# A change to a kernel

A Trainium2 kernel in raw Bass. Each change is traced through the code before it is run; then its result is given, and at the end why.

## The inputs

The reference program's inputs, by name, type and shape:

~~~text
L0_attn_x: float32 [2, 1024, 128]
L0_attn_Wq: float32 [128, 1024]
L0_attn_bq: float32 [1024]
L0_attn_Wkv: float32 [128, 256]
L0_attn_bkv: float32 [256]
L0_attn_Wo: float32 [1024, 128]
L0_ffn_router_w: float32 [128, 14]
L0_ffn_w1: float32 [14, 128, 256]
L0_ffn_b1: float32 [14, 256]
L0_ffn_w2: float32 [14, 256, 128]
L0_ffn_b2: float32 [14, 128]
L1_attn_W_in: float32 [128, 512]
L1_attn_W_delta: float32 [256, 256]
L1_attn_b_delta: float32 [256]
L1_attn_W_B: float32 [256, 16]
L1_attn_W_C: float32 [256, 16]
L1_attn_A_log: float32 [256, 16]
L1_attn_D_param: float32 [256]
L1_attn_W_out: float32 [256, 128]
L1_ffn_gate_w: float32 [8, 128]
L1_ffn_w1: float32 [8, 512, 128]
L1_ffn_w2: float32 [8, 128, 512]
~~~

## The kernel

This version passes the check below. Parts that the changes do not touch are left out, as marked.

~~~python
from contextlib import ExitStack
import numpy as np
import concourse.bass as bass
from concourse import mybir
ALU = mybir.AluOpType
ACT = mybir.ActivationFunctionType
F32 = mybir.dt.float32
BF16 = mybir.dt.bfloat16
F32R = mybir.dt.float32r
I32 = mybir.dt.int32
U32 = mybir.dt.uint32
AX_X = mybir.AxisListType.X
P = 128
B, T, D = 2, 1024, 128
NT = B * T // P
TB = T // P
BANK = 512
HEADS = 8
EPS = 1e-5
SCALE = float(D) ** -0.5
MASKED = -1e30
STATE = 16
INNER = 2
KEPT = 3e38
SHARED = 2
MOE = [(14, 1, 2), (8, 2, 4), (8, 2, 4)]
ROWS = [(0, NT), (0, TB), (TB, NT)]
# ... lines 28 to 34 stand in the diff
    k, m = np.arange(P)[:, None], np.arange(P)[None, :]
    parts = {
# ... lines 37 to 43 left out
    at, cols, where = 0, [], {}
# ... lines 45 to 58 left out
def build(nc, A, out, scratch):
    _, WHERE = small_constants()
    with ExitStack() as ctx:
        def sb(name, shape, dt=F32):
            return ctx.enter_context(nc.sbuf_tensor(name, shape, dt))
        def sem(name):
            return ctx.enter_context(nc.semaphore(name))
# ... lines 66 to 96 left out
        GA = sb("GA", [P, NT, D])
        w_in = sb("w_in", [P, 4 * D])
        w_dl = sb("w_dl", [P, 2, 2 * D])
        b_dl = sb("b_dl", [P, 2])
        w_bc = sb("w_bc", [P, 2, 32])
        a_lg = sb("a_lg", [P, 2, STATE])
        a_sc = sb("a_sc", [P, 2, STATE])
        d_par = sb("d_par", [P, 2])
        w_out = sb("w_out", [P, 2, D])
        bk = sb("bk", [P, 1])
        bq = sb("bq", [P, HEADS])
# ... lines 108 to 118 stand in the diff
            if dt != F32:
                a = a.bitcast(dt)
            if len(shape) == 2:
                a = a.rearrange("p (a b) -> p a b", a=shape[0])
            return a
        peT = room(0, [T])
# ... lines 125 to 128 left out
        QF = room(14 * KB, [BANK])
# ... lines 130 to 132 left out
        PT = room(29 * KB, [12, BANK])
# ... lines 134 to 145 left out
        BS = room(HEAD_END, [2, T])
        CS = room(HEAD_END + 8 * KB, [2, T])
        DL0 = room(HEAD_END + 16 * KB, [2, T])
        DU0 = room(HEAD_END + 24 * KB, [2, T])
        YA0 = room(HEAD_END + 32 * KB, [2, T])
        SR0 = room(HEAD_END + 40 * KB, [2, T])
        DA = room(HEAD_END + 48 * KB, [2, T])
        HS0 = room(HEAD_END + 56 * KB, [T])
        DB = room(HEAD_END + 60 * KB, [T])
        HC = room(HEAD_END + 64 * KB, [2, T])
        pickb = room(HEAD_END + 72 * KB, [16 * P]).bitcast(BF16).rearrange("p (r m) -> p r m", m=P)
        second_w = room(0, [8, 4 * P])
        UT1 = room(16 * KB, [2, T])
# ... lines 159 to 171 stand in the diff
        UTb, SRb, DLb, DUb, YAb = (BS, UT1), (SR0, SR1), (DL0, DL1), (DU0, DU1), (YA0, YA1)
        S1b = (DA, chunks(GA[:].rearrange("p t d -> p (t d)")))
        S2b = (room(HEAD_END + 56 * KB, [2, T]), chunks(XNT[:]))
# ... lines 175 to 177 left out
        PS = ctx.enter_context(nc.psum_tensor("PS", [P, 8, BANK], F32))
        def bank(k, n=BANK):
            return PS[:, k, 0:n]
# ... lines 181 to 195 left out
        s_lgr = sem("logits_read")
        s_kp = sem("keys_in_psum")
        s_ke = sem("keys_ready")
# ... lines 199 to 204 left out
        s_rkr = sem("ranks_read")
        s_slot = sem("slots_ready")
        s_eid = sem("tile_experts_ready")
# ... lines 208 to 210 left out
        s_qr = sem("query_left_psum")
        s_qh = sem("query_high_ready")
        s_qe = sem("query_ready")
        s_kf = sem("key_summed")
        s_kh = sem("key_high_ready")
        s_qk = sem("scores_ready")
        s_nm = sem("negmax_ready")
        s_ex = sem("probs_ready")
        s_tc = sem("probs_transposed")
        s_ed = sem("probsT_ready")
        s_pv = sem("head_out_in_psum")
        s_ue = sem("head_out_ready")
        s_ri = sem("inverse_sum_ready")
        s_wo = sem("projected_in_psum")
        s_we = sem("projected_added")
        s_mw = [sem(f"expert_weights{i}") for i in range(4)]
        s_mw2 = sem("second_matrices_loaded")
# ... lines 228 to 240 left out
        s_ue2 = sem("inner_ready")
        s_dp = sem("delta_in_psum")
        s_da1 = sem("delta_abs_ready")
        s_dr = sem("delta_psum_read")
        s_dw = sem("delta_one_plus_ready")
        s_dl = sem("delta_log_ready")
        s_du = sem("delta_u_ready")
        s_bp = sem("bc_rows_in_psum")
        s_r3 = sem("bc_split_ready")
# ... lines 250 to 260 left out
        s_bcc = sem("bc_rows_copied")
        s_bcd = sem("bc_rows_stored")
# ... lines 263 to 269 stand in the diff
        s_yp = sem("y_added_in_psum")
        s_yt = sem("y_gated")
# ... lines 272 to 282 left out
        def turned(pt, i, part, c):
            n, at = (i + 1, 0) if i < 4 else (4, 4) if part == 0 else (i - 3, 8)
# ... lines 285 to 296 stand in the diff
        def _(sp):
            def load_x(q):
                sp.dma_start(X[:, 4 * q:4 * q + 4, :],
                             A["x"].rearrange("b (t p) d -> p (b t) d", p=P)[:, 4 * q:4 * q + 4, :]
                             ).then_inc(s_x[q], 16)
            def load_wq(g, h, i, free):
                if free is not None:
                    sp.wait_ge(s_qp, free)
                sp.dma_start(wq[:, i, :], A["WqH"][h]).then_inc(s_wq[i], 16)
# ... lines 306 to 369 left out
            def first_expert_loads():
# ... lines 371 to 373 left out
                def group(p, s, first):
# ... lines 375 to 382 left out
                    for i in range(4):
                        e = sp.value_load(eid[0][0:1, bass.ds(4 * p + i, 1)], min_val=0, max_val=e_n - 1)
                        sp.dma_start(W4[s][:, i, :], A["w_0"][bass.ds(e, 1)].rearrange("o p n -> (o p) n")
                                     ).then_inc(s_mw[s], 16)
                for s in range(4):
                    group(s, s, True)
                with sp.Fori(1, QUADS // 4) as r:
# ... lines 390 to 398 stand in the diff
                        sp.wait_ge(s_mtp[1], p - 1)
                    sp.dma_start(MX1[:, 2 * s:2 * s + 2, :],
                                 xs[1][bass.ds(p * 2 * P, 2 * P), :].rearrange("(i p) d -> p i d", p=P)).then_inc(s_mx[1][s], 16)
                    if free:
                        sp.wait_ge(s_mhp[1], 2 * p - 2)
                    for i in range(2):
# ... lines 405 to 415 stand in the diff
                sp.wait_ge(s_eid, 3)
                sp.wait_ge(s_sc[2], 16 * TB * MOE[2][1])
                with sp.Fori(PAIRS // 2, PAIRS) as r:
# ... lines 419 to 430 left out
        def _(pool):
# ... lines 432 to 444 left out
            def query_low(g, hf):
                pool.wait_ge(s_qh, 2 * g + hf + 1)
                sl = slice(hf * BANK, (hf + 1) * BANK)
                nc.gpsimd.tensor_tensor(QL[:, sl], QF, QH[:, sl].bitcast(F32), ALU.subtract).then_inc(s_qe, 1)
            def attention_first():
                query_low(0, 0)
                for h in range(HEADS):
# ... lines 452 to 454 left out
                        pool.wait_ge(s_zf, 16 * zero_fills)
                    if h:
# ... lines 457 to 462 stand in the diff
                    pool.wait_ge(s_xy[c], 16 * n)
                else:
# ... lines 465 to 491 stand in the diff
            for t in range(TB):
                gather(0, 0, t, GA[:, t, :], s_g0[0])
# ... lines 494 to 504 left out
            def add(n, c, shared=True, first=False):
# ... lines 506 to 532 left out
        def _(act):
            def deviation(ph):
                act.wait_ge(s_var, ph + 1)
                r = slice((ph % 2) * TB, (ph % 2 + 1) * TB)
                nc.scalar.activation(lnt[:, 1, r], lnt[:, 0, r], ACT.Sqrt).then_inc(s_sd, 1)
            def take_transposed(ph):
                for q in range(2):
                    act.wait_ge(s_tp, 2 * ph + q + 1)
                    nc.scalar.copy(XNT[:, (2 * (ph % 2) + q) * BANK:(2 * (ph % 2) + q + 1) * BANK],
                                   bank(TURN_BANK[ph] + q)).then_inc(s_xnt, 1)
            def gate_exp(ph):
                act.wait_ge(s_ein, ph + 1)
                n = NT * MOE[0][0] if ph == 0 else TB
                src = rt[:, 0, 0:n] if ph == 0 else rs1[:, 5, 0:n]
                dst = rt[:, 1, 0:n] if ph == 0 else rs1[:, 6, 0:n]
                nc.scalar.activation(dst, src, ACT.Exp).then_inc(s_eout, 1)
            for ph in range(2):
                deviation(ph)
                take_transposed(ph)
            def keys_values(b):
# ... lines 553 to 560 stand in the diff
                nc.scalar.copy(OT[:, s, :], bank(6)).then_inc(s_ue, 1)
            def query_high(g, hf):
                act.wait_ge(s_qr, 2 * g + hf + 1)
                nc.scalar.copy(QH[:, hf * BANK:(hf + 1) * BANK], QF).then_inc(s_qh, 1)
            def keep_turned(g, i):
                for part in range(1 if i < 4 else 2):
                    c = i if i < 4 else 4 + 2 * (i - 4) + part
                    act.wait_ge(s_tc, 12 * g + c + 1)
                    dst, src = turned(PT, i, part, c)
                    nc.scalar.copy(dst, src).then_inc(s_ed, 1)
            def exps(g, i):
                act.wait_ge(s_nm, 8 * g + i + 1)
                nk = (i + 1) * P
                s = i % 2
# ... lines 575 to 590 stand in the diff
                        keep_turned(g - 1, 7)
                    if i == 4 and pending:
# ... lines 593 to 604 left out
            def attention_first():
                query_high(0, 0)
                head(0, False, True)
                with act.Fori(1, 7) as g:
                    head(g, True, True)
                head(7, True, False, True)
                out_evac(0, 15)
# ... lines 612 to 624 stand in the diff
                out_evac(1, 32)
            def experts_first():
# ... lines 627 to 648 left out
            def pair_in(p):
                act.wait_ge(s_mtp[1], p + 1)
                nc.scalar.copy(MXT1, PS[:, 4, 0:2 * P].rearrange("p (i n) -> p i n", i=2)).then_inc(s_mt[1], 1)
            def pair_out(p, s, times):
                act.wait_ge(s_myp[1], p)
                if times is not None:
                    act.wait_ge(s_mo[1][s], times)
                nc.scalar.copy(MY1[:, 2 * s:2 * s + 2, :], PS[:, 7, 0:2 * P].rearrange("p (i n) -> p i n", i=2)).then_inc(s_my[1], 1)
                act.wait_ge(s_my[1], p)
                act.dma_start(ys[1][bass.ds((p - 1) * 2 * P, 2 * P), :].rearrange("(i p) d -> p i d", p=P), MY1[:, 2 * s:2 * s + 2, :]
                              ).then_inc(s_mo[1][s], 16)
            def pair_hidden(p):
                for i in range(2):
                    act.wait_ge(s_mhp[1], 2 * p + i + 1)
                    nc.scalar.activation(MH1[:, 4 * i:4 * i + 4, :], bank(5 + i).rearrange("p (c n) -> p c n", n=P),
                                         ACT.Relu).then_inc(s_mh[1], 1)
            def inner(b):
                for q in range(8):
                    act.wait_ge(s_up, 8 * b + q + 1)
                    c, hf = q // 2, q % 2
                    dst = (UTb if c < 2 else SRb)[b][:, c % 2, hf * BANK:(hf + 1) * BANK]
                    nc.scalar.activation(dst, bank(INNER_BANKS[b][q % len(INNER_BANKS[b])]), ACT.Silu).then_inc(s_ue2, 1)
            def skip(b):
                act.wait_ge(s_ue2, 8 * b + 8)
                if b:
                    act.wait_ge(s_xdA, 2 * STATE)
                for c in range(2):
                    nc.scalar.activation(YAb[b][:, c, :], UTb[b][:, c, :], ACT.Identity, scale=d_par[:, c:c + 1]).then_inc(s_yi, 1)
            def step_sizes(b):
# ... lines 678 to 686 stand in the diff
                if b:
                    for c in range(2):
                        act.wait_ge(s_xy[c], 16 * STATE)
                nc.scalar.activation(S3b[b], S1b[b], ACT.Ln).then_inc(s_dl, 1)
# ... lines 691 to 698 left out
            def copy_c(n, free=True):
# ... lines 700 to 702 left out
                nc.scalar.copy(c_half, bank(3)).then_inc(s_cc, 1)
# ... lines 704 to 706 left out
            deviation(2)
            take_transposed(2)
            inner(0)
            skip(0)
# ... lines 711 to 740 stand in the diff
                pair_hidden(p + 1)
            for n in range(SHARED + 1):
                decay(n, n > 0)
                if n == SHARED:
# ... lines 745 to 757 left out
        def _(pe):
            mm = nc.tensor.matmul
# ... lines 760 to 766 left out
            def logits(ph):
                m = max(0, ph - 1)
                at, col = LOGIT_AT[m]
                e_n = MOE[m][0]
                pe.wait_ge(s_xnt, 2 * ph + 2)
                for t in range(TB * (ph % 2), TB * (ph % 2) + TB):
                    u = col + (t - ROWS[m][0]) * e_n
                    r = mm(PS[:, at, u:u + e_n], XNT[:, t * P:(t + 1) * P], wgate[min(m, 1)][:], start=True, stop=True)
                if ph:
                    r.then_inc(s_lg, 1)
            def ranks(m):
# ... lines 778 to 783 stand in the diff
            def keys_values(b):
                quads = (2 * b, 2 * b + 1)
                pe.wait_ge(s_xnt, 2 * b + 2)
                for q in quads:
                    mm(bank(KEY_BANK[q]), wkv[:, 0:D], XNT[:, q * BANK:(q + 1) * BANK], start=True, stop=True).then_inc(s_kp, 1)
                for q in quads:
                    if q == 3:
                        pe.wait_ge(s_kf, 5)
                    for t in range(4):
                        dst = PS[:, VALUE_BANK[q], t * D:(t + 1) * D]
# ... lines 794 to 810 left out
            def three(dst, a, b_, ra, rb, first):
                mm(dst, a[0][ra], b_[0][rb], start=first, stop=False, skip_group_check=True)
                mm(dst, a[0][ra], b_[1][rb], start=False, stop=False, skip_group_check=True)
                return mm(dst, a[1][ra], b_[0][rb], start=False, stop=True, skip_group_check=True)
            def scores(g, b, i, free):
                if free:
                    pe.wait_ge(s_ex, 8 * g + i - 1)
                nk = (i + 1) * P
                s = 2 * (i % 2)
# ... lines 820 to 826 stand in the diff
                pe.wait_ge(s_ex, 8 * g + i + 1)
                for part in range(1 if i < 4 else 2):
                    c = i if i < 4 else 4 + 2 * (i - 4) + part
                    if not (first and c < 2):
                        pe.wait_ge(s_ed, 12 * g + c - 1)
                    lo, hi = 4 * part, min(i + 1, 4 * part + 4)
# ... lines 833 to 836 left out
            def out_part(g, b, group, part, free=True):
# ... lines 838 to 845 left out
                for j in ((2 * part, 2 * part + 1) if group else (part,)):
                    lo = max(0, j - 4 * group) * P
                    r = mm(PS[:, 6, lo:BANK], V[:, j, :], PT[:, 4 * group + j, lo:BANK], start=j == 0, stop=True,
                           skip_group_check=True)
                if part == 3:
                    r.then_inc(s_pv, 1)
            def inner(b, steps=range(8)):
                banks = INNER_BANKS[b]
                for q in steps:
                    c, hf = q // 2, q % 2
                    if q >= len(banks):
                        pe.wait_ge(s_ue2, 8 * b + q - len(banks) + 1)
                    if q == 0:
                        pe.wait_ge(s_xnt, 6 + 2 * b)
                    mm(bank(banks[q % len(banks)]), w_in[:, c * P:(c + 1) * P],
                       XNT[:, b * T + hf * BANK:b * T + (hf + 1) * BANK], start=True, stop=True).then_inc(s_up, 1)
            def project(g, h, s):
                pe.wait_ge(s_ue, 2 * g + 1 + s)
                for t in range(4):
                    r = mm(PS[:, 7, t * P:(t + 1) * P], OT[:, s, t * P:(t + 1) * P],
# ... lines 866 to 872 stand in the diff
                        pe.wait_ge(s_lgr, b + 1)
# ... lines 874 to 880 stand in the diff
                        turn(g - 1, 7)
                    if pending and 1 <= i <= 4:
# ... lines 883 to 967 left out
            def turn_pair(p, s, times):
                pe.wait_ge(s_mx[1][s], 16 * times)
                if not (isinstance(p, int) and p == 0):
                    pe.wait_ge(s_mt[1], p)
# ... lines 972 to 978 stand in the diff
                pe.wait_ge(s_mw1[s], 32 * times)
                for i in range(2):
                    for c in range(4):
                        r = mm(PS[:, 5 + i, c * P:(c + 1) * P], mw1[:, 2 * s + i, c * P:(c + 1) * P], MXT1[:, i, :],
# ... lines 983 to 989 stand in the diff
                    for c in range(4):
                        r = mm(PS[:, 7, i * P:(i + 1) * P], MH1[:, 4 * i + c, :],
                               second_w[:, bass.ds(es[i], 1), c * P:(c + 1) * P].rearrange("p o m -> p (o m)"),
                               start=(c == 0), stop=(c == 3))
                r.then_inc(s_myp[1], 1)
            def step_sizes(b):
# ... lines 996 to 1006 stand in the diff
                               start=(k == 0), stop=(k == 1))
                r.then_inc(s_bp, 1)
# ... lines 1009 to 1011 left out
            pe.wait_ge(s_ke, 4)
# ... lines 1013 to 1025 left out
            def spread_b(n, free=True):
                if free:
                    pe.wait_ge(s_sn, 2 * n)
                spread_row(0, n).then_inc(s_b, 1)
            def spread_c(n, free=True, shared=True):
                if free:
                    pe.wait_ge(s_hc, 2 * n)
                    if shared:
                        pe.wait_ge(s_hp, n - SHARED)
                spread_row(2, n + STATE).then_inc(s_c, 1)
            def through_identity(src, c, first):
                for hf in range(2):
                    r = mm(bank(4 + 2 * c + hf), ident, src[:, c, hf * BANK:(hf + 1) * BANK], start=first, stop=True,
                           skip_group_check=True)
                return r
            def add_y(n, c, first=False):
                pe.wait_ge(s_hc, 2 * n + c + 1)
                if c == 1:
                    pe.wait_ge(s_hp, n + 1 - SHARED)
# ... lines 1045 to 1050 stand in the diff
                        for k in range(2):
# ... lines 1052 to 1092 stand in the diff
                spread_b(n + 1)
                add_y(n, 0, n is LATE)
                spread_c(n + 1)
                add_y(n, 1, n is LATE)
                if part_of_base is not None:
                    pe.wait_ge(s_ya, 2 * LATE - 1 + part_of_base)
# ... lines 1099 to 1108 left out
        def _(dve):
# ... lines 1110 to 1114 left out
            ts, tt = nc.vector.tensor_scalar, nc.vector.tensor_tensor
            stt, cp = nc.vector.scalar_tensor_tensor, nc.vector.tensor_copy
# ... lines 1117 to 1244 left out
            def keys_values(b):
                if b == 0:
                    dve.wait_ge(s_wat, 16 * 6)
                else:
                    dve.wait_ge(s_qe, 2 * HEADS)
                for q in (2 * b, 2 * b + 1):
                    dve.wait_ge(s_kp, q + 1)
                    sl = slice((q % 2) * BANK, (q % 2 + 1) * BANK)
# ... lines 1253 to 1258 stand in the diff
                    tt(KL[:, sl], QF, KH[:, sl].bitcast(F32), ALU.subtract).then_inc(s_ke, 1)
# ... lines 1260 to 1269 stand in the diff
                dve.wait_ge(s_qk, 8 * g + i + 1)
                s = i % 2
                sc = PS[:, 2 * s:2 * s + 2, :].rearrange("p a n -> p (a n)")
                nc.vector.tensor_reduce(nmax[:, i % 4:i % 4 + 1], sc[:, 0:(i + 1) * P], AX_X, ALU.max,
                                        negate=True).then_inc(s_nm, 1)
            def inverse(g, s):
                dve.wait_ge(s_ex, 8 * g + 4 + 4 * s)
# ... lines 1277 to 1287 left out
            def head(g, pending, follow, x_prev=True, beside=None, after={}):
# ... lines 1289 to 1313 left out
            def attention_first():
                batch[0] = 0
                q_evac(0, 0, True)
                head(0, False, True, beside=routing(0))
                head(1, True, True, False)
                with dve.Fori(2, 7) as gg:
# ... lines 1320 to 1335 stand in the diff
                nc.vector.tensor_tensor_scan(HS0, DA[:, c, :], drive, 0.0, ALU.mult, ALU.add).then_inc(s_xsn, 1)
            def first_c(n, c):
                dve.wait_ge(s_xcl[n % 2], 16 * (n // 2 + 1))
                dve.wait_ge(s_xsn, 2 * n + c + 1)
                if n:
# ... lines 1341 to 1351 stand in the diff
                sizes = step_parts(0)
                head(8, False, True, beside=routing(1), after={i + 1: (part,) for i, part in enumerate(sizes)})
# ... lines 1354 to 1367 stand in the diff
                    dve.wait_ge(s_mtp[0], p + 1)
                    cp(MXT[:, 4 * s:4 * s + 4, :], bank(s).rearrange("p (i n) -> p i n", n=P)).then_inc(s_mt[0], 1)
                def result(p, w, s, times):
                    dve.wait_ge(s_myp[0], p + 1)
                    if times is not None:
                        dve.wait_ge(s_mo[0][s], 16 * times)
                    tt(MY[:, 4 * s:4 * s + 4, :], bank(4).rearrange("p (i n) -> p i n", n=P),
                       W4[w][:, :, 4 * P + 2:4 * P + 2 + D], ALU.add).then_inc(s_my[0], 1)
# ... lines 1376 to 1398 left out
            def combine_second(b):
                for q in (2 * b, 2 * b + 1):
                    dve.wait_ge(s_g1[q], 16 * 8)
                    for k in range(2):
                        if k:
                            dve.wait_ge(s_gu, NT + 8 * q + 4)
                        for t in range(4):
                            x = X[:, 4 * q + t, :]
                            stt(x, G1b[q // 2][:, 8 * (q % 2) + 4 * k + t, :], wsel[1 + b][:, k, 4 * (q % 2) + t:4 * (q % 2) + t + 1], x,
                                ALU.mult, ALU.add).then_inc(s_gu, 1)
            def step_parts(b):
                w, e, ln, dl = S1b[b], S2b[b], S3b[b], DLb[b]
                def one_plus():
                    dve.wait_ge(s_da1, 5 * b + 5)
# ... lines 1413 to 1419 stand in the diff
                    link(tt(dl, dl, e, ALU.subtract))
                def more():
                    dve.wait_ge(s_dl, b + 1)
                    link(tt(dl, dl, ln, ALU.add))
                def times():
                    dve.wait_ge(s_ue2, 8 * b + 8)
# ... lines 1426 to 1447 left out
            def bc_parts():
                dve.wait_ge(s_bp, 2)
                dve.wait_ge(s_zf, 16 * zero_fills)
                bcr = PS[0:32, 0:2, :].rearrange("p a n -> p (a n)")
                rest, mid = S2b[1][0:32, 0, :], S2b[1][0:32, 1, 0:BANK].bitcast(BF16)
                link(cp(R3[0:32, :], bcr))
                link(tt(rest, bcr, R3[0:32, :], ALU.subtract))
                link(cp(mid, rest))
                link(cp(R3[32:64, :], mid))
                link(tt(rest, rest, mid, ALU.subtract))
                cp(R3[64:96, :], rest).then_inc(s_r3, 1)
# ... lines 1459 to 1489 left out
            def gated(b):
                for c in range(2):
                    if b:
                        dve.wait_ge(s_yp, 2 * (STATE - LATE) - 1 + c)
                        y = PS[:, 4 + 2 * c:6 + 2 * c, :].rearrange("p a n -> p (a n)")
                    else:
                        dve.wait_ge(s_xy[c], 16 * STATE)
                        y = YA0[:, c, :]
                    tt(SRb[b][:, c, :], y, SRb[b][:, c, :], ALU.mult).then_inc(s_yt, 1)
            def scan_out(b):
                for q in range(2):
                    dve.wait_ge(s_op, 2 * b + q + 1)
                    x = X[:, 8 * b + 4 * q:8 * b + 4 * q + 4, :].rearrange("p t d -> p (t d)")
                    tt(x, bank(OUT_BANK[b] + q), x, ALU.add).then_inc(s_oe, 1)
# ... lines 1504 to 1519 stand in the diff
            with dve.Fori(SHARED + 1, LATE) as n:
                state(n, True)
            state(LATE, True)
            with dve.Fori(LATE + 1, STATE) as n:
# ... lines 1524 to 1530 left out
def kernel(**inputs):
# ... lines 1532 to 1542 left out
    w_1 = np.concatenate([rows_of(get("L1_ffn_w1").transpose(0, 2, 1)), rows_of(get("L1_ffn_w2").transpose(0, 2, 1))], 2)
# ... lines 1544 to 1560 left out
    scratch = {
        "rows_in": [nc.dram_tensor(f"rows_in{m}", (n * P, D), F32, kind="Internal").ap() for m, n in enumerate(tiles)],
        "rows_out": [nc.dram_tensor(f"rows_out{m}", (n * P, D), F32, kind="Internal").ap() for m, n in enumerate(tiles)],
        "bc_rows": nc.dram_tensor("bc_rows", (32, T), F32, kind="Internal").ap(),
# ... lines 1565 to 1568 left out
~~~

## The check

Each version is built for the chip and then run in the instruction-level simulator with its race detector on. The run must end, and the outputs must be finite and agree with the reference within bounds. A version can fail by a data race, a semaphore race, a deadlock, NaN or inf, wrong values, a read of memory that it has not written, or a refusal by the build. The simulator fills memory that was never written with NaN and refuses most reads of bytes that still belong to an earlier tile.

## Change 1, to the kernel above

~~~diff
--- before.py
+++ after.py
@@ -28,7 +28,7 @@
 TILES = [4 * -(-(((t1 - t0) * P * k + e * (P - 1)) // P) // 4) for (e, k, _), (t0, t1) in zip(MOE, ROWS)]
 QUADS = TILES[0] // 4
 PAIRS = TILES[1] // 2
-AHEAD = 4
+AHEAD = 8
 LATE = (2 * PAIRS - AHEAD) // 2
 W_ROW = [2 * f * P + (2 + D if m == 0 else 0) for m, (_, _, f) in enumerate(MOE)]
 def small_constants():
@@ -108,11 +108,13 @@
         nmax = sb("nmax", [P, 4])
         rsum = sb("rsum", [P, TB])
         rinv = sb("rinv", [P, TB])
-        KH, KL = sb("KH", [P, T], F32R), sb("KL", [P, T], F32R)
-        QH, QL = sb("QH", [P, T], F32R), sb("QL", [P, T], F32R)
         KB = 256
         HEAD_END, MOE_END, END = 53 * KB, 90 * KB, 133 * KB
         ROOM = sb("ROOM", [P, END])
+        with ExitStack() as first_split:
+            KH, KL, QH, QL = (first_split.enter_context(nc.sbuf_tensor(n, [P, T], F32R)) for n in ("KH", "KL", "QH", "QL"))
+        LATER = sb("LATER", [P, 4 * T])
+        K1, Q1 = LATER[:, 0:T], LATER[:, T:2 * T]
         def room(at, shape, dt=F32):
             n = int(np.prod(shape))
             a = ROOM[:, at:at + n]
@@ -159,13 +161,12 @@
         SR1 = room(24 * KB, [2, T])
         DL1 = room(32 * KB, [2, T])
         DU1 = room(40 * KB, [2, T])
-        mw1 = room(HEAD_END, [4, 4 * P])
-        at = HEAD_END + 8 * KB
-        MX1 = room(at, [4, D])
-        MXT1 = room(at + 2 * KB, [2, P])
-        MY1 = room(at + 3 * KB, [4, D])
-        c_half = room(at + 5 * KB, [BANK])
-        MH1 = HS0.rearrange("p (i n) -> p i n", n=P)
+        mw1 = LATER[:, 2 * T:4 * T].rearrange("p (i n) -> p i n", i=4)
+        MH1 = K1.rearrange("p (i n) -> p i n", n=P)
+        MX1 = Q1[:, 0:BANK].rearrange("p (i n) -> p i n", n=D)
+        c_half = Q1[:, BANK:T]
+        MXT1 = room(48 * KB, [2, P])
+        MY1 = room(49 * KB, [4, D])
         HS = DU0
         YA1 = DL0
         chunks = lambda ap: ap.rearrange("p (c t) -> p c t", c=2)
@@ -263,7 +264,8 @@
         s_xbl = [sem(f"b_row_spread{i}") for i in range(2)]
         s_xcl = [sem(f"c_row_spread{i}") for i in range(2)]
         s_xdA = sem("first_decay_ready")
-        s_xdb = sem("first_drive_ready")
+        s_xdp = sem("first_low_drive_ready")
+        s_xdb = sem("first_high_drive_ready")
         s_xsn = sem("first_state_ready")
         s_xhc = sem("first_state_c_ready")
         s_xy = [sem(f"first_y_added{c}") for c in range(2)]
@@ -285,12 +287,12 @@
             src = PS[:, 4 + c % 2, 0:n * P].rearrange("p (j q) -> p j q", q=P)
             return pt[:, at:at + n, (i % 4) * P:(i % 4 + 1) * P], src
         TURN_BANK = (4, 6, 2, 2)
-        RANK_AT = ((6, 0, 256), (6, 0, 256), (4, 256, 384))
-        LOGIT_AT = ((4, 0), (4, 0), (7, 256))
+        RANK_AT = ((6, 0, 256), (6, 0, 256), (0, 0, 256))
+        LOGIT_AT = ((4, 0), (4, 0), (3, 0))
         KEY_BANK = (1, 2, 5, 6)
         VALUE_BANK = (3, 0, 7, 5)
-        INNER_BANKS = ((0, 1, 5, 6, 7), (0, 1, 2, 3))
-        STEP_BANKS = (2, 3, 5, 6)
+        INNER_BANKS = ((0, 1, 5, 6, 7), (0, 1, 2))
+        STEP_BANKS = ((2, 3, 5, 6), (2, 3, 2, 3))
         OUT_BANK = (2, 0)
         block = ctx.enter_context(nc.Block())
         @block.sync
@@ -390,9 +392,6 @@
                     for s in range(4):
                         group(4 * r + s, s, False)
             def second_expert_loads():
-                sp.wait_ge(s_we, 4 * HEADS)
-                for e in range(MOE[1][0]):
-                    sp.dma_start(second_w[:, e, :], A["w_1"][e][:, 4 * P:8 * P]).then_inc(s_mw2, 16)
                 def rows(p, s):
                     free = not (isinstance(p, int) and p < 2)
                     if free:
@@ -405,11 +404,19 @@
                         e = sp.value_load(eid[1][0:1, bass.ds(2 * p + i, 1)], min_val=0, max_val=MOE[1][0] - 1)
                         sp.dma_start(mw1[:, 2 * s + i, :], A["w_1"][bass.ds(e, 1)].rearrange("o p n -> (o p) n")[:, 0:4 * P]
                                      ).then_inc(s_mw1[s], 16)
-                sp.wait_ge(s_xhc, 2 * STATE)
+                def second_matrices(experts):
+                    for e in experts:
+                        sp.dma_start(second_w[:, e, :], A["w_1"][e][:, 4 * P:8 * P]).then_inc(s_mw2, 16)
                 sp.wait_ge(s_eid, 2)
                 sp.wait_ge(s_sc[1], 16 * TB * MOE[1][1])
+                sp.wait_ge(s_ex, 16 * TB)
                 rows(0, 0)
                 rows(1, 1)
+                second_matrices((7, 0, 1, 2))
+                sp.wait_ge(s_pv, 4 * HEADS)
+                second_matrices((5, 6))
+                sp.wait_ge(s_wo, 4 * HEADS)
+                second_matrices((3, 4))
                 with sp.Fori(1, PAIRS // 2) as r:
                     rows(2 * r, 0)
                     rows(2 * r + 1, 1)
@@ -457,6 +464,13 @@
                         scatter(0, range(NT * (h - 1) // (HEADS - 1), NT * h // (HEADS - 1)))
                     if h < HEADS - 1:
                         query_low(h + 1, 0)
+            def low_drive(n):
+                pool.wait_ge(s_xbl[n % 2], 16 * (n // 2 + 1))
+                if n:
+                    pool.wait_ge(s_xsn, 2 * n - 1)
+                else:
+                    pool.wait_ge(s_du, 1)
+                nc.gpsimd.tensor_tensor(DB, DU0[:, 0, :], BS[:, n % 2, :], ALU.mult).then_inc(s_xdp, 1)
             def y_add(n, c):
                 pool.wait_ge(s_xhc, 2 * n + c + 1)
                 if n:
@@ -465,27 +479,25 @@
                     pool.wait_ge(s_yi, c + 1)
                 nc.gpsimd.dma_start(YA0[:, c, :], HC[:, c, :], accum_op=ALU.add).then_inc(s_xy[c], 16)
             def attention_second():
-                query_low(HEADS, 0)
                 for t in range(TB, NT):
-                    if t == TB + 3:
-                        query_low(HEADS, 1)
                     gather(0, 0, t, GA[:, t, :], s_g0[1])
-                query_low(HEADS + 1, 0)
+                low_drive(0)
                 for h in range(1, HEADS):
                     n = 2 * h - 2
+                    low_drive(n + 1)
                     y_add(n, 0)
-                    query_low(HEADS + h, 1)
+                    y_add(n, 1)
                     if h == 1:
                         pool.wait_ge(s_slot, 2)
                     scatter(1, range(TB * (h - 1) // (HEADS - 1), TB * h // (HEADS - 1)))
-                    y_add(n, 1)
-                    if h < HEADS - 1:
-                        query_low(HEADS + h + 1, 0)
+                    low_drive(n + 2)
                     y_add(n + 1, 0)
                     y_add(n + 1, 1)
-                for n in (STATE - 2, STATE - 1):
-                    y_add(n, 0)
-                    y_add(n, 1)
+                y_add(STATE - 2, 0)
+                low_drive(STATE - 1)
+                y_add(STATE - 2, 1)
+                y_add(STATE - 1, 0)
+                y_add(STATE - 1, 1)
             attention_first()
             for i in range(2):
                 pool.wait_ge(s_mo[0][i], 16 * (QUADS // 2))
@@ -553,8 +565,9 @@
                 for q in (2 * b, 2 * b + 1):
                     act.wait_ge(s_vp, q + 1)
                     nc.scalar.copy(V[:, 4 * (q % 2):4 * (q % 2) + 4, :], bank(VALUE_BANK[q])).then_inc(s_ve, 1)
-                    act.wait_ge(s_kf, 2 * q + 2)
-                    nc.scalar.copy(KH[:, (q % 2) * BANK:(q % 2 + 1) * BANK], QF).then_inc(s_kh, 1)
+                    if b == 0:
+                        act.wait_ge(s_kf, 2 * q + 2)
+                        nc.scalar.copy(KH[:, (q % 2) * BANK:(q % 2 + 1) * BANK], QF).then_inc(s_kh, 1)
             keys_values(0)
             def out_evac(s, done):
                 act.wait_ge(s_pv, done)
@@ -575,16 +588,16 @@
                 sc = PS[:, 2 * s:2 * s + 2, :].rearrange("p a n -> p (a n)")
                 nc.scalar.activation(PR[:, s, 0:nk], sc[:, 0:nk], ACT.Exp, bias=nmax[:, i % 4:i % 4 + 1],
                                      accum_out=rsum[:, i:i + 1]).then_inc(s_ex, 1)
-            def head(g, pending, follow, last=False, after={}):
+            def head(g, pending, follow, last=False, split=True, after={}):
                 for i in range(8):
                     if isinstance(g, int) and g % HEADS == 0 and i == 3:
                         gate_exp(g // HEADS)
                     if i == 5 and last:
                         act.wait_ge(s_wsc, 16 * 8)
                         nc.scalar.activation(a_sc[:], a_lg[:], ACT.Exp).then_inc(s_as, 1)
-                    if i == 3:
+                    if i == 3 and split:
                         query_high(g, 1)
-                    if i == 7 and follow:
+                    if i == 7 and follow and split:
                         query_high(g + 1, 0)
                     if i == 0 and pending:
                         out_evac(0, 2 * g - 1)
@@ -612,13 +625,12 @@
                 keep_turned(7, 7)
                 out_evac(1, 16)
             def attention_second():
-                query_high(8, 0)
-                head(8, False, True, after={7: (0, 0)})
+                head(8, False, True, split=False, after={7: (0, 0)})
                 for g in range(9, 16):
                     n = 2 * (g - 9)
                     if g == 10:
                         nc.scalar.copy(pickb, bc(cst["pick"], 2, P)).then_inc(s_as, 1)
-                    head(g, True, g < 15, after={0: (n, 1), 2: (n + 1, 0), 3: (n + 1, 1), 6: (n + 2, 0)})
+                    head(g, True, g < 15, split=False, after={0: (n, 1), 2: (n + 1, 0), 4: (n + 1, 1), 6: (n + 2, 0)})
                 out_evac(0, 31)
                 keep_turned(15, 7)
                 first_decay(STATE - 2, 1)
@@ -678,9 +690,11 @@
                 for q in range(4):
                     act.wait_ge(s_dp, 4 * b + q + 1)
                     c, sl = q // 2, slice((q % 2) * BANK, (q % 2 + 1) * BANK)
-                    nc.scalar.activation(S1b[b][:, c, sl], bank(STEP_BANKS[q]), ACT.Abs, bias=b_dl[:, c:c + 1]).then_inc(s_da1, 1)
-                    nc.scalar.activation(DLb[b][:, c, sl], bank(STEP_BANKS[q]), ACT.Relu, bias=b_dl[:, c:c + 1]).then_inc(s_dr, 1)
+                    nc.scalar.activation(S1b[b][:, c, sl], bank(STEP_BANKS[b][q]), ACT.Abs, bias=b_dl[:, c:c + 1]).then_inc(s_da1, 1)
+                    nc.scalar.activation(DLb[b][:, c, sl], bank(STEP_BANKS[b][q]), ACT.Relu, bias=b_dl[:, c:c + 1]).then_inc(s_dr, 1)
                 act.wait_ge(s_da1, 5 * b + 4)
+                if b:
+                    act.wait_ge(s_r3, 1)
                 nc.scalar.activation(S2b[b], S1b[b], ACT.Exp, scale=-1.0).then_inc(s_da1, 1)
             def logarithm(b):
                 act.wait_ge(s_dw, b + 1)
@@ -711,30 +725,33 @@
             step_sizes(0)
             logarithm(0)
             attention_second()
-            deviation(3)
-            take_transposed(3)
-            inner(1)
             first_decay(STATE - 1, 0)
             first_decay(STATE - 1, 1)
-            skip(1)
-            step_sizes(1)
-            act.wait_ge(s_xhc, 2 * STATE)
             pair_in(0)
+            deviation(3)
             pair_hidden(0)
             pair_in(1)
+            take_transposed(3)
             pair_out(1, 0, None)
             pair_hidden(1)
-            gate_exp(2)
-            logarithm(1)
+            inner(1)
+            pair_in(2)
             pair_out(2, 1, None)
-            pair_in(2)
             pair_hidden(2)
+            step_sizes(1)
             pair_in(3)
             pair_out(3, 0, 16)
             pair_hidden(3)
+            gate_exp(2)
+            logarithm(1)
+            skip(1)
+            for p in range(4, AHEAD):
+                pair_in(p)
+                pair_out(p, (p - 1) % 2, 16 * ((p - 1) // 2))
+                pair_hidden(p)
             def beside(n, p, times):
+                pair_in(p)
                 pair_out(p, 1, times)
-                pair_in(p)
                 pair_hidden(p)
                 pair_in(p + 1)
                 pair_out(p + 1, 0, times + 16)
@@ -778,6 +795,8 @@
                 n = span[m] * MOE[m][0]
                 at, one, other = RANK_AT[m]
                 pe.wait_ge(s_ohb, m + 1)
+                if m == 2:
+                    pe.wait_ge(s_r3, 1)
                 mm(PS[:, at, one:one + n], beforeb[:], ohb[:, 0:n], start=True, stop=True)
                 mm(PS[:, at, other:other + n], onesb[:], ohb[:, 0:n], start=True, stop=True).then_inc(s_rk, 1)
             pe.wait_ge(s_cst, 16)
@@ -820,7 +839,11 @@
                 q = (slice(None), slice(i * P, (i + 1) * P))
                 for lo in range(0, nk, BANK):
                     hi = min(nk, lo + BANK)
-                    three(PS[:, s + lo // BANK, 0:hi - lo], (QH, QL), (KH, KL), q, (slice(None), slice(lo, hi)), True)
+                    dst = PS[:, s + lo // BANK, 0:hi - lo]
+                    if b:
+                        mm(dst, Q1[:, i * P:(i + 1) * P], K1[:, lo:hi], start=True, stop=False, skip_group_check=True)
+                    else:
+                        three(dst, (QH, QL), (KH, KL), q, (slice(None), slice(lo, hi)), True)
                 mm(PS[:, s + i // 4, (i % 4) * P:(i % 4 + 1) * P], identb[:], causalb[:], start=False, stop=True,
                    skip_group_check=True).then_inc(s_qk, 1)
             def turn(g, i, first=False):
@@ -866,7 +889,8 @@
                            wo[:, bass.ds(h, 1), :].rearrange("p o d -> p (o d)"), start=True, stop=True)
                 r.then_inc(s_wo, 1)
             def head(g, b, h, s, pending, follow):
-                pe.wait_ge(s_qe, 2 * g + 1)
+                s_query = s_qr if b else s_qe
+                pe.wait_ge(s_query, 2 * g + 1)
                 for i in range(8):
                     opening = isinstance(g, int) and g % HEADS == 0
                     if opening and i == 1:
@@ -874,7 +898,7 @@
                     if opening and i == 3:
                         ranks(b)
                     if i == 4:
-                        pe.wait_ge(s_qe, 2 * g + 2)
+                        pe.wait_ge(s_query, 2 * g + 2)
                     scores(g, b, i, not (isinstance(g, int) and g == 0 and i < 2))
                     if i == 0 and pending:
                         out_part(g - 1, b, 0, 3)
@@ -972,7 +996,7 @@
                 for i in range(2):
                     r = nc.tensor.transpose(PS[:, 4, i * P:(i + 1) * P], MX1[:, 2 * s + i, :], ident)
                 r.then_inc(s_mtp[1], 1)
-            def experts_of(p):
+            def ids(p):
                 return [pe.value_load(eid[1][0:1, bass.ds(2 * p + i, 1)], min_val=0, max_val=MOE[1][0] - 1) for i in range(2)]
             def hidden_pair(p, s, times):
                 pe.wait_ge(s_mt[1], p + 1)
@@ -983,7 +1007,10 @@
                                start=True, stop=True)
                     r.then_inc(s_mhp[1], 1)
             def result_pair(p, es):
-                if not (isinstance(p, int) and p == 0):
+                if isinstance(p, int) and p == 0:
+                    pe.wait_ge(s_we, 4 * HEADS)
+                    pe.wait_ge(s_mw2, 16 * MOE[1][0])
+                else:
                     pe.wait_ge(s_my[1], p)
                 for i in range(2):
                     pe.wait_ge(s_mh[1], 2 * p + i + 1)
@@ -996,11 +1023,16 @@
                 pe.wait_ge(s_ue2, 8 * b + 8)
                 for q in range(4):
                     c, hf = q // 2, q % 2
+                    if b and q >= 2:
+                        pe.wait_ge(s_dr, 4 * b + q - 1)
+                    elif b and q == 1:
+                        pe.wait_ge(s_lgr, 3)
                     for k in range(2):
-                        r = mm(bank(STEP_BANKS[q]), w_dl[:, k, c * P:(c + 1) * P], UTb[b][:, k, hf * BANK:(hf + 1) * BANK],
+                        r = mm(bank(STEP_BANKS[b][q]), w_dl[:, k, c * P:(c + 1) * P], UTb[b][:, k, hf * BANK:(hf + 1) * BANK],
                                start=(k == 0), stop=(k == 1))
                     r.then_inc(s_dp, 1)
             def bc_rows(b):
+                pe.wait_ge(s_ue2, 8 * b + 8)
                 for hf in range(2):
                     for k in range(2):
                         r = mm(PS[0:32, hf, :], w_bc[:, k, :], UTb[b][:, k, hf * BANK:(hf + 1) * BANK],
@@ -1045,6 +1077,8 @@
                 through_identity(HC, c, first).then_inc(s_yp, 1)
             def scan_out(b):
                 pe.wait_ge(s_yt, 2 * b + 2)
+                if b == 0:
+                    pe.wait_ge(s_dr, 8)
                 for q in range(2):
                     for t in range(4):
                         tt = 4 * q + t
@@ -1052,41 +1086,61 @@
                             r = mm(PS[:, OUT_BANK[b] + q, t * P:(t + 1) * P], SRb[b][:, k, tt * P:(tt + 1) * P], w_out[:, k, :],
                                    start=(k == 0), stop=(k == 1))
                     r.then_inc(s_op, 1)
-            def two_pairs(p, times, between=None):
-                first, second = experts_of(p), experts_of(p + 1)
-                turn_pair(p, 0, times)
+            def two_pairs(p, times, between, more=True):
                 hidden_pair(p, 0, times)
+                es = ids(p)
                 turn_pair(p + 1, 1, times)
-                result_pair(p, first)
+                result_pair(p, es)
                 hidden_pair(p + 1, 1, times)
-                if between:
-                    between()
-                result_pair(p + 1, second)
+                es = ids(p + 1)
+                if more:
+                    turn_pair(p + 2, 0, times + 1)
+                between()
+                result_pair(p + 1, es)
+            pe.wait_ge(s_eid, 2)
+            turn_pair(0, 0, 1)
+            hidden_pair(0, 0, 1)
+            es = ids(0)
+            turn_pair(1, 1, 1)
             transposes(3)
+            result_pair(0, es)
+            hidden_pair(1, 1, 1)
+            es = ids(1)
             logits(3)
             inner(1)
+            turn_pair(2, 0, 2)
+            result_pair(1, es)
+            hidden_pair(2, 0, 2)
+            es = ids(2)
+            bc_rows(1)
             step_sizes(1)
+            turn_pair(3, 1, 2)
+            result_pair(2, es)
+            hidden_pair(3, 1, 2)
+            es = ids(3)
             ranks(2)
-            bc_rows(1)
-            pe.wait_ge(s_dr, 8)
+            for p in range(4, AHEAD):
+                turn_pair(p, p % 2, p // 2 + 1)
+                result_pair(p - 1, es)
+                hidden_pair(p, p % 2, p // 2 + 1)
+                es = ids(p)
+                if p == 5:
+                    scan_out(0)
             pe.wait_ge(s_rkr, 3)
-            pe.wait_ge(s_lgr, 3)
-            pe.wait_ge(s_eid, 2)
-            pe.wait_ge(s_mw2, 16 * MOE[1][0])
-            two_pairs(0, 1)
-            two_pairs(2, 2)
-            scan_out(0)
-            pe.wait_ge(s_r3, 1)
             pe.wait_ge(s_as, 2)
             spread_b(0, False)
+            turn_pair(AHEAD, 0, AHEAD // 2 + 1)
+            result_pair(AHEAD - 1, es)
             pe.wait_ge(s_oe, 2)
             pe.wait_ge(s_eid, 3)
             for n in range(SHARED + 1):
                 spread_c(n, n > 0, False)
                 two_pairs(AHEAD + 2 * n, AHEAD // 2 + n + 1, lambda: spread_b(n + 1))
-            with pe.Fori(SHARED + 1, LATE) as n:
+            with pe.Fori(SHARED + 1, LATE - 1) as n:
                 spread_c(n)
                 two_pairs(AHEAD + 2 * n, n + AHEAD // 2 + 1, lambda: spread_b(n + 1))
+            spread_c(LATE - 1)
+            two_pairs(2 * PAIRS - 2, PAIRS, lambda: spread_b(LATE), False)
             spread_c(LATE)
             pe.wait_ge(s_my[1], 2 * PAIRS)
             def late(n, part_of_base=None):
@@ -1253,6 +1307,10 @@
                     if q:
                         dve.wait_ge(s_ke, q)
                     stt(QF, bank(KEY_BANK[q]), bk[:, 0:1], peT[:, sl], ALU.add, ALU.add).then_inc(s_kf, 1)
+                    if b:
+                        dve.wait_ge(s_kf, q + 3)
+                        ts(K1[:, sl], QF, SCALE, None, ALU.mult).then_inc(s_ke, 1)
+                        continue
                     dve.wait_ge(s_kf, 2 * q + 1)
                     ts(QF, QF, SCALE, None, ALU.mult).then_inc(s_kf, 1)
                     dve.wait_ge(s_kh, q + 1)
@@ -1260,10 +1318,11 @@
             keys_values(0)
             def q_evac(g, hf, first=False):
                 dve.wait_ge(s_qp, 2 * g + hf + 1)
-                if not first:
+                if not first and batch[0] == 0:
                     dve.wait_ge(s_qe, 2 * g + hf)
                 h = g - 8 * batch[0]
-                stt(QF, bank(7), bq[:, bass.ds(h, 1)], peT[:, hf * BANK:(hf + 1) * BANK], ALU.add,
+                to = Q1[:, hf * BANK:(hf + 1) * BANK] if batch[0] else QF
+                stt(to, bank(7), bq[:, bass.ds(h, 1)], peT[:, hf * BANK:(hf + 1) * BANK], ALU.add,
                     ALU.add).then_inc(s_qr, 1)
             batch = [0]
             def neg_max(g, i):
@@ -1320,16 +1379,13 @@
                     head(gg, True, True)
                 head(7, True, False)
                 head_end(7)
-            def first_drive(n, c):
-                if c == 0:
-                    dve.wait_ge(s_xbl[n % 2], 16 * (n // 2 + 1))
-                    if n:
-                        dve.wait_ge(s_xsn, 2 * n - 1)
-                drive = BS[:, n % 2, :] if c else DB
-                tt(drive, DU0[:, c, :], BS[:, n % 2, :], ALU.mult).then_inc(s_xdb, 1)
+            def high_drive(n):
+                dve.wait_ge(s_xdp, n + 1)
+                b_row = BS[:, n % 2, :]
+                tt(b_row, DU0[:, 1, :], b_row, ALU.mult).then_inc(s_xdb, 1)
             def first_scan(n, c):
                 dve.wait_ge(s_xdA, 2 * n + c + 1)
-                dve.wait_ge(s_xdb, 2 * n + c + 1)
+                dve.wait_ge(*((s_xdb, n + 1) if c else (s_xdp, n + 1)))
                 if n or c:
                     dve.wait_ge(s_xhc, 2 * n + c)
                 drive = BS[:, n % 2, :] if c else DB
@@ -1341,11 +1397,11 @@
                     dve.wait_ge(s_xy[c], 16 * n)
                 tt(HC[:, c, :], HS0, CS[:, n % 2, :], ALU.mult).then_inc(s_xhc, 1)
             def first_state(n):
-                first_drive(n, 0)
-                first_drive(n, 1)
-                for c in range(2):
-                    first_scan(n, c)
-                    first_c(n, c)
+                first_scan(n, 0)
+                first_c(n, 0)
+                high_drive(n)
+                first_scan(n, 1)
+                first_c(n, 1)
             def attention_second():
                 batch[0] = 1
                 q_evac(8, 0)
@@ -1354,14 +1410,15 @@
                 for g in range(9, 16):
                     n = 2 * (g - 9)
                     head(g, True, g < 15, g > 9, after={
-                        0: (lambda: first_drive(n, 0), lambda: first_drive(n, 1)),
-                        1: (lambda: first_scan(n, 0), lambda: first_c(n, 0)),
+                        0: (lambda: first_scan(n, 0),),
+                        1: (lambda: first_c(n, 0), lambda: high_drive(n)),
                         2: (lambda: first_scan(n, 1),),
-                        3: (lambda: first_c(n, 1), lambda: first_drive(n + 1, 0)),
-                        4: (lambda: first_drive(n + 1, 1),),
-                        5: (lambda: first_scan(n + 1, 0),),
-                        6: (lambda: first_c(n + 1, 0),),
-                        7: (lambda: first_scan(n + 1, 1), lambda: first_c(n + 1, 1))})
+                        3: (lambda: first_c(n, 1),),
+                        4: (lambda: first_scan(n + 1, 0),),
+                        5: (lambda: first_c(n + 1, 0), lambda: high_drive(n + 1)),
+                        6: (lambda: first_scan(n + 1, 1),),
+                        7: (lambda: first_c(n + 1, 1),)})
+                first_state(STATE - 2)
                 head_end(15)
             def experts_first():
                 def rows(p, s):
@@ -1413,7 +1470,6 @@
                     ts(w, e, 1.0, None, ALU.add).then_inc(s_dw, 1)
                 def lost():
                     dve.wait_ge(s_dw, b + 1)
-                    dve.wait_ge(s_dl, b + 1)
                     link(stt(e, w, 1.0, e, ALU.subtract, ALU.subtract))
                 def less():
                     dve.wait_ge(s_dr, 4 * b + 4)
@@ -1504,16 +1560,15 @@
             statistics(3)
             variance(3)
             rows_out(3)
-            first_state(STATE - 2)
+            first_state(STATE - 1)
             route(2)
-            first_state(STATE - 1)
+            bc_parts()
             take_ranks(2)
             place(2)
+            gated(0)
             for part in step_parts(1):
                 part()
-            gated(0)
             pick_weights(2)
-            bc_parts()
             scan_out(0)
             for n in range(SHARED + 1):
                 state(n, n > 0, shared=n - SHARED + 1 if n >= SHARED else 0)
~~~

### Trace

1. Hunks in order.
- `AHEAD` goes 4→8 and `LATE` follows. KH/KL/QH/QL move into an inner stack whose bytes become `LATER` (K1, Q1).
- mw1, MH1, MX1, c_half move into LATER. MXT1 and MY1 move to room 48 and 49 KB.
- New `s_xdp`. RANK_AT[2] is bank 0, LOGIT_AT[2] bank 3, INNER_BANKS[1] (0,1,2), STEP_BANKS[1] (2,3,2,3).
- SP: second_w loads are staged; the `s_we` and `s_xhc` waits go.
- Pool: query_low leaves batch 1 and low_drive enters.
- ACT: no split in batch 1, new pair order, an `s_r3` wait.
- PE: one fp32 product per score block; pair pipeline rebuilt; waits moved.
- DVE: K1/Q1 written directly, high_drive, bc_parts and gated earlier, an `s_dl` wait removed.

2. Space and aliasing. The four T-wide tensors leave and a 4T tensor takes their place, so the total is unchanged. K1 covers KH, Q1 covers KL, and mw1 covers QH and QL. Is KH still being read when K1 is written? DVE waits `s_kp` 3, raised by a PE matmul issued after head 7's scores. The Trainium skill's TensorE page says matmuls complete in program order, so those reads are over. Q1's first write waits `s_qp` 17, also later on PE.

3. Key counts. Batch 0 leaves s_kf = 4. For q=2, stt makes 5 and the wait is `q + 3` = 5; q=3 gives 6 and 6. PE's `s_kf, 5` for value bank 5 still means key bank 5 was read. s_ke reaches 3, then 4. ACT's dropped s_kh increments pair with DVE's skipped waits (`continue`).

4. Q1 is overwritten per head. Half 0 was last read by scores 3, half 1 by scores 7 of the head before. q_evac waits s_qp, so safety rests on PE issuing the query product after those scores; those lines are left out. PE's read waits `s_qr` 2g+1, 17 for g=8, matching 16 from batch 0. Fp32 operands on both sides are legal, as in through_identity.

5. Room at 48 KB. PT spans 29 to 53 KB, so MXT1 (48–49) and MY1 (49–51) lie on PT slots 9 and 10. pair_in(0) waits s_mtp[1] from turn_pair(0), issued after the last out_part. DU1 ends at 48 KB, so neither meets it.

6. second_w. Expert 7 is 14–16 KB (QF); 0 and 1 are peT. They follow `s_ex` 128, which follows the last scores and so the last q_evac. Experts 5,6 follow s_pv 32 (two per head, 16 heads); 3,4 follow s_wo 32. The owners of 4–14 KB are left out. mw1 and MX1 also load after s_ex 128, when Q1 is dead.

7. Drives. low_drive(n) waits s_xsn 2n−1, which is scan(n−1,0), the last reader of DB. At n=0, DB lies on S2b[0]'s second half; `s_du` 1 comes from `times`, after `less` read e. high_drive waits s_xdp n+1 before overwriting the b row. s_xdb is now one per n, and first_scan uses n+1. Any other waiter on s_xdb is unseen; the row is read last by scan(n,1), counted by s_xsn.

8. Cycle between Pool, DVE and ACT? Pool: low 0, low 1 (xsn 1), y(0,·), low 2 (xsn 3), y(1,·). DVE scan(1,0) needs low 1, issued before y(0,0). Middle, n=6: low 7 waits xsn 13, low 8 waits xsn 15, each met by the scan before. End: y(14,0), low 15 waits xsn 29, met by first_state(14). ACT decay(n+1,1) at i=4 needs scan(n,1), placed after 2; decay(14,1) precedes out_evac(1,32). It advances.

9. Banks after attention. logits(3) writes bank 3 after s_xnt 8, so ACT has read the transposes. inner(1) q=3 waits s_ue2 9, the bank 0 reader. bc_rows waits s_ue2 16. step_sizes(1): q=1 waits s_lgr 3; q=2 waits s_dr 5 (bank 2 read), q=3 waits 6. ranks(2) in bank 0 waits s_r3. scan_out(0) on 2,3 waits s_dr 8; spread_b waits s_rkr 3 and spread_c follows s_oe 2. Bank 7's first result waits s_we 32.

10. Could ACT's new `s_r3` wait close a cycle? gate_exp(2) sits behind it, and bc_parts follows route(2). If route(2) waited for that exp, it would hang. In the passing order ACT reached gate_exp(2) only after s_xhc 32, produced by first_state(15) after route(2), so route(2) does not wait for it. bc_parts needs s_bp 2. PE reaches that after result 1 and hidden 2, which ACT's earlier pair calls serve; s_lgr 3 comes from route(2).

11. bc_parts scratches XNT: its PE readers (inner, logits) precede bc_rows on PE, and ACT's Exp into XNT waits s_r3. The removed `s_dl` wait: `lost` reads w, as Ln does, and writes e, so nothing conflicts.

12. Pairs. TILES[1]=24, PAIRS=12, LATE=8. Ahead: pairs 0–7, then turn 8 with times 5. n=0 does 8,9; n=3..6 does 14–21; the tail does 22,23 with times 12. turn(p+1) always follows hidden(p), so MXT1 is free; hidden(p) follows result(p−1), which waited mh 2p and covers banks 5,6 and MH1. MY1: pair_out(4) waits 16, pair_out(7) 48. beside's caller is left out; n=0 needs 48.

13. Pairs from 12 on need s_eid 3, waited before the n loop; ids up to 7 need only 2. PE at p=5 waits gated(0), which follows place(2), fed by ranks(2), issued earlier on PE.

14. No fault is found on the printed lines. The riskiest access is Q1's rewrite by q_evac while scores read it; `dve.wait_ge(s_qp, 2 * g + hf + 1)` closes it given PE order. Next is ACT's s_r3 wait, closed by step 10. Remaining doubt lies in unseen counts, chiefly beside's times. The forecast is a pass.

Verdict before the run: it passes the check (chance of passing: 75 in 100).

### Result

The version passed the check. It also gave the right result on a Trainium2 chip.

## Why change 1 passed

A near version failed with a data race:

~~~text
PsumBankConflict: PSUM bank conflict (core 0): PE WRITE(PS) and the earlier Activation READ(PS) both use PSUM bank 7, partitions 0-31, and nothing orders them: the earlier instruction is Activation instruction #519 and engine PE is only synchronized with Activation instructions through #518.
Prior Instruction I-2362 : ACT TensorCopy wait:S[expert_out_in_psum1]>=1 out=[dt.float32@ROOM_set+12544:[[34048, 128], [1, 256]]] in=[dt.float32@PS_set+3584:[[4096, 128], [1, 256]]]  update:S[expert_out_ready1]++1
[cut]
~~~

From that version to this one:

~~~diff
--- before.py
+++ after.py
@@ -288,9 +288,9 @@
             return pt[:, at:at + n, (i % 4) * P:(i % 4 + 1) * P], src
         TURN_BANK = (4, 6, 2, 2)
-        RANK_AT = ((6, 0, 256), (6, 0, 256), (4, 256, 384))
-        LOGIT_AT = ((4, 0), (4, 0), (7, 256))
+        RANK_AT = ((6, 0, 256), (6, 0, 256), (0, 0, 256))
+        LOGIT_AT = ((4, 0), (4, 0), (3, 0))
         KEY_BANK = (1, 2, 5, 6)
         VALUE_BANK = (3, 0, 7, 5)
-        INNER_BANKS = ((0, 1, 5, 6, 7), (0, 1, 2, 3))
+        INNER_BANKS = ((0, 1, 5, 6, 7), (0, 1, 2))
         STEP_BANKS = ((2, 3, 5, 6), (2, 3, 2, 3))
         OUT_BANK = (2, 0)
@@ -796,4 +796,6 @@
                 at, one, other = RANK_AT[m]
                 pe.wait_ge(s_ohb, m + 1)
+                if m == 2:
+                    pe.wait_ge(s_r3, 1)
                 mm(PS[:, at, one:one + n], beforeb[:], ohb[:, 0:n], start=True, stop=True)
                 mm(PS[:, at, other:other + n], onesb[:], ohb[:, 0:n], start=True, stop=True).then_inc(s_rk, 1)
@@ -1024,4 +1026,6 @@
                     if b and q >= 2:
                         pe.wait_ge(s_dr, 4 * b + q - 1)
+                    elif b and q == 1:
+                        pe.wait_ge(s_lgr, 3)
                     for k in range(2):
                         r = mm(bank(STEP_BANKS[b][q]), w_dl[:, k, c * P:(c + 1) * P], UTb[b][:, k, hf * BANK:(hf + 1) * BANK],
@@ -1123,5 +1127,5 @@
                 if p == 5:
                     scan_out(0)
-            pe.wait_ge(s_r3, 1)
+            pe.wait_ge(s_rkr, 3)
             pe.wait_ge(s_as, 2)
             spread_b(0, False)
~~~

The weakest place is the small routing matmuls that PE now interleaves with the expert pairs. PE issues `result_pair(0, es)` into bank 7, then `hidden_pair(1, 1, 1)`, then `logits(3)`. ACT copies that result in `pair_out(1, 0, None)`, after `take_transposed(3)`. `logits(3)` waits only `pe.wait_ge(s_xnt, 2 * ph + 2)`, which is 8 and is raised before that copy.

In the near version `LOGIT_AT` placed these logits in bank 7 from column 256. The message shows that pair: a PE write of bank 7 against ACT #519, the copy waiting `expert_out_in_psum1` >= 1, with PE ordered only through #518. Disjoint columns do not help. The Trainium skill's PSUM page says to guard by bank and quadrant.

Here `LOGIT_AT` ends in `(3, 0)`. Bank 3 was last read by `take_transposed(3)`, which `s_xnt` 8 covers. `INNER_BANKS[1]` leaves bank 3 out, and `pe.wait_ge(s_lgr, 3)` guards its next write in `step_sizes(1)`. The ranks likewise leave bank 4, which `pair_in` reads, for bank 0 behind `pe.wait_ge(s_r3, 1)`. A race on the old rank bank was not run.

The trace in hindsight. The forecast was right. Step 9 decided it: logits in bank 3 after `s_xnt` 8, `inner(1)` held to banks 0, 1 and 2, `s_lgr` 3 before the bank is reused, and `s_r3` before ranks in bank 0. It did not name the old bank 7 hazard, and step 14 ranked Q1's rewrite as riskier. Steps 4, 6, 10 and 12 leaned in part on left-out lines: the query product's place on PE, the owners of 4 to 14 KB, the raiser of `s_lgr`, and the times given to `beside`. The simulator pass settles those doubts for its run, and the chip gave the right result.

To carry over. When PE work is interleaved with a pipeline whose results another engine evacuates, check every small matmul's PSUM bank against the latest evacuation that its semaphore covers, whatever columns it uses.
